# A change to a kernel

A Trainium2 kernel in raw Bass. Each change is traced through the code before it is run; then its result is given, and at the end why.

## The inputs

From the reference program:

~~~python
kernel_name = 'mk_conv_preact_d2_conv_nhwc64_r2_232b6f'
~~~

The reference program's inputs, by name, type and shape:

~~~text
x: float32 [8, 128, 128, 32]
L0_conv_w15: float32 [5, 5, 96, 32]
L0_conv_b15: float32 [32]
L0_conv_w25: float32 [5, 5, 32, 32]
L0_conv_b25: float32 [32]
L0_conv_w13: float32 [3, 3, 96, 32]
L0_conv_b13: float32 [32]
L0_conv_w23: float32 [3, 3, 32, 32]
L0_conv_b23: float32 [32]
L0_conv_w12: float32 [2, 2, 96, 32]
L0_conv_b12: float32 [32]
L0_conv_w22: float32 [2, 2, 32, 32]
L0_conv_b22: float32 [32]
L0_conv_wd1: float32 [3, 3, 32, 32]
L0_conv_bd1: float32 [32]
L0_conv_wd2: float32 [3, 3, 32, 32]
L0_conv_bd2: float32 [32]
L0_conv_wd3: float32 [3, 3, 32, 32]
L0_conv_bd3: float32 [32]
L0_conv_wca: float32 [1, 1, 32, 96]
L0_conv_bca: float32 [96]
L0_conv_wcb: float32 [3, 3, 128, 32]
L0_conv_bcb: float32 [32]
L0_conv_bn_gamma: float32 [32]
L0_conv_bn_beta: float32 [32]
L0_conv_bn_mean: float32 [32]
L0_conv_bn_var: float32 [32]
L0_conv_whf: float32 [1, 1, 96, 32]
L0_conv_bhf: float32 [32]
L1_conv_codebook: float32 [512, 32]
~~~

## The kernel

This version passes the check below. Parts that the changes do not touch are left out, as marked.

~~~python
import numpy as np
import concourse.bass as bass
from concourse import mybir
from concourse.alu_op_type import AluOpType as ALU
from contextlib import ExitStack
ACT = mybir.ActivationFunctionType
F32 = mybir.dt.float32
F32R = mybir.dt.float32r
U32 = mybir.dt.uint32
P = 128
IMAGES, HEIGHT, WIDTH, CH = 8, 128, 128, 32
CODES = 512
ROWS = HEIGHT // 2
COLS = WIDTH // 2
BLK = 4
JN = COLS // BLK
PAD = 2
RP = ROWS + 2 * PAD
HALF = JN // 2
# ... lines 20 to 28 stand in the diff
KST = PARTS * CH + 2
LEAK = 0.3
PRIMED = 1
GN_EPS, BN_EPS = 1e-5, 1e-3
LL, HL, LH, HH = range(4)
BANDS = (LH, HL, HH)
CONVS = {
    "w15": (3, (-2, -1, 0, 1, 2), (-2, -1, 0, 1, 2)),
    "w13": (3, (-1, 0, 1), (-1, 0, 1)),
    "w25": (1, (-2, -1, 0, 1, 2), (-2, -1, 0, 1, 2)),
    "w12": (3, (0, 1), (0, 1)),
    "w23": (1, (-1, 0, 1), (-1, 0, 1)),
    "w22": (1, (0, 1), (0, 1)),
    "wd1": (1, (-2, 0, 2), (-2, 0, 2)),
    "wd2": (1, (-2, 0, 2), (-2, 0, 2)),
    "wd3": (1, (-2, 0, 2), (-2, 0, 2)),
    "wca": (3, (0,), (0,)),
# ... lines 46 to 59 stand in the diff
SLOTS, FIRST = weight_slots()
NW = FIRST["end"]
ORDER = ["w15", "w13", "w25", "w12", "w23", "w22", "wd1", "wd2", "wd3"]
GROUP = {}
# ... lines 64 to 66 left out
for _m in range(3):
    for _h in range(2):
        GROUP["wca", _m, _h] = len(GROUP)
for _n in ("whf", "wcb"):
    for _h in range(2):
        GROUP[_n, _h] = len(GROUP)
NG = len(GROUP)
RING = 4
assert NG % RING == 0
COL = {n: i for i, n in enumerate(["b15", "b13", "b12", "b25", "b23", "b22", "bd1", "bd2", "bd3", "bca0", "bca1",
                                   "bca2", "bcb", "bn_gamma", "bn_beta", "bn_mean", "bn_var", "bhf"])}
# ... lines 78 to 122 stand in the diff
MAKER = {"w25": "w15", "w23": "w13", "w22": "w12", "wd2": "wd1", "wd3": "wd2", "wca": "wd3"}
LEAKY = ORDER
HAS_EDGE = ["w15", "w13", "w12", "wd1", "wd2"]
def last_products():
    seen = {}
    for i, x in enumerate(PLAN):
        if x[0] == "mm":
            key = ("wca", x[3], x[2]) if x[1] == "wca" else (x[1], x[2])
# ... lines 131 to 147 stand in the diff
        def sb(name, shape, dt=F32):
            return ctx.enter_context(nc.sbuf_tensor(name, shape, dt))
        def sem(name):
            return ctx.enter_context(nc.semaphore(name))
# ... lines 152 to 154 left out
        gmean = sb("gmean", [P, P])
# ... lines 156 to 159 left out
        cst = sb("cst", [P, CODES], F32R)
        yh = sb("yh", [P, 2, 2, P], F32R)
        yl = sb("yl", [P, 2, 2, P], F32R)
        yst = sb("yst", [P, 2, BLK, 2, P], F32R)
        xnat = sb("xnat", [P, 2, CW])
        xord = sb("xord", [P, 2, CW])
        xt = sb("xt", [P, 2, 2, 2, 2, ROWS])
        sd = sb("sd", [P, 2, 2, 2, ROWS])
        chigh = xt[:, 0].rearrange("p w j e i -> p (w j e i)").bitcast(F32R)
# ... lines 169 to 175 stand in the diff
        z = sb("z", [P, 2, HALF, ROWS])
        wtmp = z[:, :].rearrange("p e (j s) i -> p e j s i", s=2)
        ync = sb("ync", [P, 2, CW])
        vqc = sb("vqc", [P, 2, CW])
        idx = sb("idx", [P, 2, 16, 8], U32)
        top8 = sb("top8", [P, 4, 8])
        st1 = sb("st1", [P, XCHUNKS, 6])
        st2 = sb("st2", [P, XCHUNKS, 6])
# ... lines 184 to 189 left out
        scale1 = sb("scale1", [P, 1])
        shift1 = sb("shift1", [P, 1])
# ... lines 192 to 202 left out
        ring = [ctx.enter_context(nc.psum_tensor(f"ring{i}", [P, HALF, ROWS], F32)) for i in range(RING)]
        score = [ctx.enter_context(nc.psum_tensor(f"score{i}", [P, CODES], F32)) for i in range(4)]
        s_w = {n: sem(f"s_w_{n}") for n in CONVS}
# ... lines 206 to 209 left out
        s_xT = sem("s_xT")
        s_xord = sem("s_xord")
        s_xev = sem("s_xev")
        s_dwt = sem("s_dwt")
        s_agg = [sem(f"s_agg{i}") for i in range(2)]
        s_mean = [sem(f"s_mean{i}") for i in range(2)]
        s_dev = [sem(f"s_dev{i}") for i in range(2)]
        s_var = [sem(f"s_var{i}") for i in range(2)]
        s_veps = [sem(f"s_veps{i}") for i in range(2)]
# ... lines 219 to 224 stand in the diff
        s_leaky = sem("s_leaky")
# ... lines 226 to 232 stand in the diff
        s_cbs = sem("s_cbs")
        s_bias = sem("s_bias")
        s_parts = sem("s_parts")
        s_yh = sem("s_yh")
# ... lines 237 to 239 left out
        s_idx = sem("s_idx")
        s_yT = sem("s_yT")
        s_yev = sem("s_yev")
# ... lines 243 to 252 left out
        LEAKY_TILE = {"w15": ha, "w13": hb, "w12": ha, "wd1": ha, "wd2": hb, "wd3": ha}
# ... lines 254 to 263 left out
        def own(tile, half, rows=slice(PAD, PAD + ROWS)):
            return tile[:, half * HALF:(half + 1) * HALF, rows]
        def raw(par, slot):
            return bands[par][:, slot // 2, :, slot % 2, :]
        @block.sync
        def _(sp):
            def load(b, k):
                wait(sp, s_xord, XCHUNKS * b + k - 1)
                for e in range(2):
                    sp.dma_start(xnat[e * ROWS:(e + 1) * ROWS, k % 2, :],
                                 xv[b, e, :, k * CW:(k + 1) * CW] if isinstance(b, int) else
                                 xv[bass.ds(b, 1), e, :, k * CW:(k + 1) * CW].rearrange("b i n -> (b i) n")
                                 ).then_inc(s_x[k % 2], 16)
            def store(v, c):
                sp.wait_ge(s_add, PRIMED + XCHUNKS * v + c + 1)
                for e in range(2):
                    sp.dma_start(ov[v, e, :, c * CW:(c + 1) * CW] if isinstance(v, int) else
                                 ov[bass.ds(v, 1), e, :, c * CW:(c + 1) * CW].rearrange("b i n -> (b i) n"),
                                 vqc[e * ROWS:(e + 1) * ROWS, c % 2, :]).then_inc(s_store[c % 2], 16)
            for dst, src in ((idn, ident), (gmean, group_mean), (prm, params), (cb4, codes4), (pmask, part_mask)):
                sp.dma_start(dst[:, :], src[:, :]).then_inc(s_const, 16)
            for k in range(XCHUNKS):
                load(0, k)
            def stack(v, j):
                if j >= 2:
                    wait_apart(sp, s_tile, TILES * v + JTILES * (j - 1), s_passed[2])
                sp.wait_ge(s_yl, JN * v + j + 1)
                for k, part in enumerate((yh, yl, yh)):
                    for g in range(BLK):
# ... lines 293 to 312 stand in the diff
        @block.tensor
        def _(pe):
            def transpose4(dst, src, last):
# ... lines 316 to 336 stand in the diff
            def bias2(v):
                pe.wait_ge(s_neg, v + 1)
                pe.wait_ge(s_cbs, v + 1)
                nc.tensor.matmul(score[2][:, :], factors[:, :], cbs[:, :], start=True, stop=True)\
# ... lines 341 to 378 stand in the diff
                    elif half == 0:
                        pe.wait_ge(s_edge, len(HAS_EDGE) * b + HAS_EDGE.index(MAKER[n]) + 1)
                elif n == "wd1":
                    if kind == 0:
                        pe.wait_ge(s_sum, 2 * b + half + 1)
# ... lines 384 to 396 stand in the diff
                key = ("wca", m, half) if n == "wca" else (n, half)
                first, last = SPAN[key]
                g = GROUP[key]
                if i == first:
                    wait(pe, s_free, NG * b + g - (RING - 1))
                if (n, half, m, kind) not in seen:
                    seen.add((n, half, m, kind))
# ... lines 404 to 413 stand in the diff
                elif i in MAP_DONE:
                    t.then_inc(s_cbmap, 1)
            def body(b, par, conv, quant, nxt):
                seen, v = set(), b - 1
                for i, step in enumerate(PLAN):
                    what = step[0]
# ... lines 420 to 444 stand in the diff
        @block.scalar
        def _(act):
            for n in CONVS:
                hi = min([f for f in FIRST.values() if f > FIRST[n]])
                act.dma_start(w_sb[:, FIRST[n]:hi, :], weights[:, FIRST[n]:hi, :]).then_inc(s_w[n], 16)
            def col(name):
                return prm[:, COL[name]:COL[name] + 1]
            def edge_copy(tiles):
# ... lines 453 to 458 stand in the diff
                bank = ring[g % RING]
                act.wait_ge(s_grp, NG * b + g + 1)
                if n in LEAKY:
                    wait(act, s_leaky, len(LEAKY) * 2 * b + g - 1)
                    nc.scalar.activation(z[:, g % 2], bank[:, :, :], ACT.Identity, bias=col("b" + n[1:]))\
# ... lines 464 to 482 stand in the diff
                    t.then_inc(s_free, 1)
                else:
                    nc.scalar.activation(br[0][:, half * HALF:(half + 1) * HALF, :], bank[:, :, :],
                                         ACT.Identity, bias=bnbh[:, :], scale=bnsh[:, :])
                    t = nc.scalar.activation(br[1][:, half * HALF:(half + 1) * HALF, :], bank[:, :, :],
                                             ACT.Sigmoid, bias=bnb[:, :], scale=bns[:, :])
                    t.then_inc(s_free, 1)
            def high(v, par, j):
                act.wait_ge(s_agg[1], v + 1)
                if j >= 2:
                    act.wait_ge(s_yst[j % 2], STACKED * ((JN // 2) * v + j // 2))
                nc.scalar.copy(yh[:, j % 2], bands[par][:, :, j].rearrange("p w e i -> p w (e i)"))\
                    .then_inc(s_yh, 1)
            def xorder(b, k):
                act.wait_ge(s_x[k % 2], 32 * ((XCHUNKS // 2) * b + k // 2 + 1))
                wait(act, s_xT, XCHUNKS * b + k - 1)
                src = xnat[:, k % 2, :].rearrange("p (j g w c) -> p w j g c", g=4, w=2, c=CH)
                dst = xord[:, k % 2, :].rearrange("p (w j g c) -> p w j g c", w=2, g=4, c=CH)
# ... lines 501 to 538 stand in the diff
                                             ACT.Identity, bias=0.0, scale=scale1[p, :])
                t.then_inc(s_hfw, 1)
            def body(b, par, conv, quant, nxt):
                v = b - 1
                for i, step in enumerate(PLAN):
                    what = step[0]
                    if nxt and i == 0:
                        for k in range(2):
                            xorder(b + 1, k)
                    if quant and what == "mean2":
                        for j in range(2):
                            high(v, 1 - par, j)
                    elif quant and what == "tile":
                        if step[1] % JTILES == JTILES // 2 and step[1] // JTILES + 2 < JN:
                            high(v, 1 - par, step[1] // JTILES + 2)
# ... lines 554 to 583 stand in the diff
            def after(ins, sem, value):
                ins.then_inc(sem, 1)
                dve.wait_ge(sem, value)
            def statistics(which, n, sem, base):
                dve.wait_ge(s_mean[which], n + 1)
                after(nc.vector.tensor_copy(mall[which][:, :], score[0][:, 0:1]), sem, base + 1)
                after(nc.vector.tensor_tensor(dev[which][:, :], mv[which][:, 0:1], mall[which][:, :],
                                              ALU.subtract), sem, base + 2)
                nc.vector.scalar_tensor_tensor(out=vsum[which][:, :], in0=dev[which][:, :],
                                               scalar=dev[which][:, :], in1=mv[which][:, 1:2], op0=ALU.mult,
                                               op1=ALU.add).then_inc(s_dev[which], 1)
            def variance(which, n):
                dve.wait_ge(s_var[which], n + 1)
                nc.vector.tensor_scalar_add(veps[which][:, :], score[1][:, 0:1], GN_EPS).then_inc(s_veps[which], 1)
                dve.wait_ge(s_rstd[which], n + 1)
            NSTEP = 2 * XCHUNKS + 4
            def xchunk(n, par, k):
                base = NSTEP * n + 2 * k
                dve.wait_ge(s_xev, XCHUNKS * n + k + 1)
                slot = xt[:, k % 2]
                nc.vector.bn_stats(st1[:, k, :], slot.rearrange("p w j e i -> p (w j e i)"))
                wait(dve, s_dwt, XCHUNKS * n + k)
                nc.vector.tensor_tensor(sd[:, 0], slot[:, 0], slot[:, 1], ALU.add).then_inc(s_dn, 1)
                nc.vector.tensor_tensor(sd[:, 1], slot[:, 1], slot[:, 0], ALU.subtract).then_inc(s_dn, 1)
                dve.wait_ge(s_dn, base + 2)
                js = slice(2 * k, 2 * k + 2)
                pair = sd[:, :].rearrange("p s j e i -> p e j s i")
                nc.vector.tensor_tensor(bands[par][:, 0, js], pair[:, 0], pair[:, 1], ALU.add)
                nc.vector.tensor_tensor(bands[par][:, 1, js], pair[:, 1], pair[:, 0], ALU.subtract)\
                    .then_inc(s_dwt, 1)
            def aggregate1(n):
                wait_apart(dve, s_dwt, XCHUNKS * (n + 1), s_passed[0])
                nc.vector.bn_aggr(mv[0][:, :], st1[:, :, :]).then_inc(s_agg[0], 1)
            def mean1(n):
# ... lines 618 to 624 stand in the diff
                dve.wait_ge(s_dn, NSTEP * (n + 1))
                nc.vector.tensor_scalar(shift1[:, :], mall[0][:, :], rstd[0][:, :], -2.0, ALU.mult, ALU.mult)\
                    .then_inc(s_norm, 1)
            def leaky(b, n, half):
                g = GROUP[n, half]
                js = slice(half * HALF, (half + 1) * HALF)
                dst = own(LEAKY_TILE[n][0], half) if n in LEAKY_TILE else br[("w25", "w23", "w22").index(n)][:, js, :]
                dve.wait_ge(s_free, NG * b + g + 1)
                nc.vector.scalar_tensor_tensor(out=dst, in0=z[:, g % 2], scalar=LEAK, in1=z[:, g % 2],
                                               op0=ALU.mult, op1=ALU.max).then_inc(s_leaky, 1)
            def branch_sum(b, half):
                js = slice(half * HALF, (half + 1) * HALF)
                dve.wait_ge(s_leaky, len(LEAKY) * 2 * b + GROUP["w22", half] + 1)
                after(nc.vector.tensor_tensor(br[0][:, js, :], br[0][:, js, :], br[1][:, js, :], ALU.add),
                      s_dc, 2 * b + half + 1)
                nc.vector.tensor_tensor(own(hb[0], half), br[0][:, js, :], br[2][:, js, :], ALU.add)\
                    .then_inc(s_sum, 1)
            QSTEP = 1 + 2 + 4 * 4 + 1 + 2 + 1 + 3
            def finish(v, par):
                bn = bands[par]
                part = wtmp[:, :].rearrange("p e j s i -> p s j e i")
                base = QSTEP * v
# ... lines 647 to 653 stand in the diff
                    .then_inc(s_dq, 1)
                nc.vector.scalar_tensor_tensor(out=raw(par, LH), in0=raw(par, LH), scalar=0.25, in1=br[2][:, :, :],
                                               op0=ALU.mult, op1=ALU.add).then_inc(s_band, 1)
                dve.wait_ge(s_dq, base + 3)
                dve.wait_ge(s_band, v + 1)
                for r in range(4):
                    js = slice(r * JN // 4, (r + 1) * JN // 4)
                    at = base + 4 + 4 * r
# ... lines 662 to 665 left out
                    dve.wait_ge(s_dq, at + 1)
# ... lines 667 to 670 left out
                    dve.wait_ge(s_dq, at + 3)
# ... lines 672 to 685 left out
            def bias2(v):
                base = QSTEP * v + 23
                hh, lo, bb = slice(0, 2 * CH), slice(2 * CH, 3 * CH), slice(3 * CH, KST)
                dve.wait_ge(s_cbs, v + 1)
                nc.vector.tensor_copy(cst[hh, :], cbs[hh, :])
                after(nc.vector.tensor_copy(chigh[lo, :], cbs[lo, :]), s_dq, base + 1)
                nc.vector.tensor_tensor(cst[lo, :], cbs[lo, :], chigh[lo, :], ALU.subtract)
                dve.wait_ge(s_bias, v + 1)
                after(nc.vector.tensor_copy(chigh[bb, :], score[2][bb, :]), s_dq, base + 2)
                after(nc.vector.scalar_tensor_tensor(out=brest[bb, :], in0=chigh[bb, :], scalar=pmask[bb, 0:1],
                                                     in1=score[2][bb, :], op0=ALU.mult, op1=ALU.add),
# ... lines 697 to 710 stand in the diff
            def body(b, par, conv, quant, nxt):
                v = b - 1
                if quant:
                    finish(v, 1 - par)
                for i, step in enumerate(PLAN):
                    what = step[0]
                    if quant and what == "mean2":
                        statistics(1, v, s_dq, QSTEP * v + 20)
                    elif quant and what == "var2":
# ... lines 720 to 749 left out
            def col(name):
                return prm[:, COL[name]:COL[name] + 1]
            nc.vector.tensor_scalar_add(bnv[:, :], col("bn_var"), BN_EPS).then_inc(s_bnv, 1)
# ... lines 753 to 759 left out
            nc.vector.tensor_scalar_mul(bhfh[:, :], col("bhf"), 0.5).then_inc(s_bn, 1)
# ... lines 761 to 767 left out
        def _(pool):
            def rsqrt(dst, src, done):
                nc.gpsimd.tensor_tensor(dst[:, :], src[:, :], power[:, :], ALU.pow).then_inc(done, 1)
            def norm(which, n):
                pool.wait_ge(s_veps[which], n + 1)
                rsqrt(rstd[which], veps[which], s_rstd[which])
            def gather(v, t):
                c, k = t // CTILES, t % CTILES
                if k == 0:
                    pool.wait_ge(s_store[c % 2], PRIMED + 32 * ((XCHUNKS // 2) * v + c // 2))
                wait_apart(pool, s_idx, TILES * v + t + 1, s_passed[1])
# ... lines 779 to 782 left out
            def low(v, par, j):
                pool.wait_ge(s_yh, JN * v + j + 1)
                nc.gpsimd.tensor_tensor(yl[:, j % 2], bands[par][:, :, j].rearrange("p w e i -> p w (e i)"),
                                        yh[:, j % 2], ALU.subtract).then_inc(s_yl, 1)
            def add(v, c):
                pool.wait_ge(s_yev, XCHUNKS * v + c + 1)
                pool.wait_ge(s_gather[c % 2], 256 * ((XCHUNKS // 2) * v + c // 2 + 1))
                nc.gpsimd.tensor_tensor(vqc[:, c % 2, :], vqc[:, c % 2, :], ync[:, c % 2, :], ALU.add)\
                    .then_inc(s_add, 1)
            def attend(b, m):
                for half in range(2):
                    js = slice(half * HALF, (half + 1) * HALF)
                    pool.wait_ge(s_free, NG * b + GROUP["wca", m, half] + 1)
                    nc.gpsimd.tensor_tensor(own(hf[m][0], half), own(hf[m][0], half), br[m][:, js, :], ALU.mult)\
                        .then_inc(s_phf, 1)
            def body(b, par, conv, quant, nxt):
                v = b - 1
                for i, step in enumerate(PLAN):
                    what = step[0]
# ... lines 802 to 806 left out
                    elif quant and what == "tile":
                        t = step[1]
                        if t % JTILES == JTILES // 2 and t // JTILES + 2 < JN:
                            low(v, 1 - par, t // JTILES + 2)
                        gather(v, t)
                        if t % CTILES == 5 and t > CTILES:
                            add(v, t // CTILES - 1)
                    elif nxt and what == "var1":
                        norm(0, b + 1)
                    elif conv and what == "mm":
                        for m in range(3):
                            if SPAN["wca", m, 1][1] == i:
                                attend(b, m)
                        if quant and SPAN["wca", 2, 1][1] == i:
                            add(v, XCHUNKS - 1)
                if quant and not conv:
                    add(v, XCHUNKS - 1)
# ... lines 824 to 830 stand in the diff
            pool.wait_ge(s_zero, 1)
            pool.wait_ge(s_bnv, 1)
            rsqrt(bnr, bnv, s_bnr)
            norm(0, 0)
# ... lines 835 to 855 stand in the diff
    from concourse.bass_utils import run_bass_kernel_spmd
    nc = bacc.Bacc("TRN2", target_bir_lowering=False, num_devices=1)
    a = {k.replace("L0_conv_", ""): np.ascontiguousarray(v) for k, v in inputs.items()}
    weights = np.concatenate([block_matrices(a[n], n) for n in CONVS], axis=1)
    bca = a["bca"].reshape(3, CH)
    a.update(bca0=bca[0], bca1=bca[1], bca2=bca[2])
    params = np.stack([np.tile(a[n], BLK) for n in COL], axis=1)
# ... lines 863 to 881 left out
~~~

## The check

Each version is built for the chip and then run in the instruction-level simulator with its race detector on. The run must end, and the outputs must be finite and agree with the reference within bounds. A version can fail by a data race, a semaphore race, a deadlock, NaN or inf, wrong values, a read of memory that it has not written, or a refusal by the build. The simulator fills memory that was never written with NaN and refuses most reads of bytes that still belong to an earlier tile.

## Change 1, to the kernel above

~~~diff
--- before.py
+++ after.py
@@ -20,9 +20,11 @@
 MAP = JN * ROWS
 XCHUNKS = 8
 CW = WIDTH // XCHUNKS * CH
+SIDE_LL = 3
 TILES = WIDTH
 JTILES = TILES // JN
 CTILES = TILES // XCHUNKS
+XTURN = 12
 BANKS = 4
 PARTS = 3
 STACKED = 16 * PARTS * BLK
@@ -46,14 +48,24 @@
     "wcb": (4, (-1, 0, 1), (-1, 0, 1)),
     "whf": (3, (0,), (0,)),
 }
-ONE_BY_ONE = ("wca", "whf")
+OWN, EDGE, LEFT, RIGHT = range(4)
+KINDS = {"w15": (OWN, EDGE), "w13": (OWN, LEFT, RIGHT), "w25": (OWN, EDGE), "w12": (OWN, RIGHT),
+         "w23": (OWN, EDGE), "w22": (OWN, EDGE), "wd1": (OWN, EDGE), "wd2": (OWN, EDGE), "wd3": (OWN, EDGE),
+         "wca": (OWN,), "wcb": (OWN, LEFT, RIGHT), "whf": (OWN,)}
+PACKED = {"w23": ((-1, False), (0, True)), "w22": ((0, True),)}
+def row_offsets(name, kind):
+    if kind == EDGE and name in PACKED:
+        return [off for off, _ in PACKED[name]]
+    return CONVS[name][1]
+def maps_of(name, kind):
+    return range(CONVS[name][0] if kind in (OWN, EDGE) else 1)
 def weight_slots():
     slots, first = {}, {}
-    for name, (maps, rows, _) in CONVS.items():
+    for name in CONVS:
         first[name] = len(slots)
-        for m in range(maps):
-            for kind in range(1 if name in ONE_BY_ONE else 2):
-                for ky in range(len(rows)):
+        for kind in KINDS[name]:
+            for m in maps_of(name, kind):
+                for ky in range(len(row_offsets(name, kind))):
                     slots[name, m, kind, ky] = len(slots)
     first["end"] = len(slots)
     return slots, first
@@ -78,45 +90,45 @@
 def make_plan():
     plan = []
     for n in ORDER:
-        maps, rows, _ = CONVS[n]
-        for kind in range(2):
+        for kind in KINDS[n]:
             for half in range(2):
-                for m in range(maps):
-                    for ky in range(len(rows)):
+                for m in maps_of(n, kind):
+                    for ky in range(len(row_offsets(n, kind))):
                         plan.append(("mm", n, half, m, kind, ky))
     for m in range(3):
         for half in range(2):
-            plan.append(("mm", "wca", half, m, 0, 0))
-    lead = 34
+            plan.append(("mm", "wca", half, m, OWN, 0))
+    for m in range(4):
+        if m == 3:
+            plan += [("mm", "whf", half, 2, OWN, 0) for half in range(2)]
+        for half in range(2):
+            for ky in range(3):
+                plan.append(("mm", "wcb", half, m, OWN, ky))
+        if m in (1, 2):
+            plan += [("mm", "whf", half, m - 1, OWN, 0) for half in range(2)]
+        plan.append(("cbmap", m))
+    for kind in (LEFT, RIGHT):
+        for half in range(2):
+            for ky in range(3):
+                plan.append(("mm", "wcb", half, 0, kind, ky))
+    lead, rear = 34, 30
     at = {lead: [("mean2",)], lead + 4: [("var2",)], lead + 8: [("bias2",)]}
-    steps = [x for c in range(XCHUNKS)
-             for x in [("ychunk", c)] + [("tile", t) for t in range(c * CTILES, (c + 1) * CTILES)]]
-    places = [i for i in range(lead + 12, len(plan) - 6)
-              if not (plan[i][1] in ("w22", "wd1", "wd2", "wd3") and plan[i][4] == 1)]
+    steps = []
+    for c in range(XCHUNKS):
+        steps.append(("ychunk", c))
+        for t in range(CTILES):
+            if t == XTURN:
+                steps.append(("xchunk", c))
+            steps.append(("tile", c * CTILES + t))
+    places = [i for i in range(lead + 12, len(plan) - rear)
+              if not (plan[i][1] in ("w22", "wd1", "wd2", "wd3") and plan[i][4] != OWN)]
     for k, x in enumerate(steps):
         at.setdefault(places[k * len(places) // len(steps)], []).append(x)
+    at.setdefault(len(plan) - rear, []).append(("mean1",))
+    at.setdefault(len(plan) - rear + 4, []).append(("var1",))
     out = []
     for i, x in enumerate(plan):
         out += at.get(i, [])
-        out.append(x)
-    cb = []
-    for m in range(4):
-        if m == 3:
-            cb += [("mm", "whf", half, 2, 0, 0) for half in range(2)]
-        for kind in range(2):
-            for half in range(2):
-                for ky in range(3):
-                    cb.append(("mm", "wcb", half, m, kind, ky))
-        if m in (1, 2):
-            cb += [("mm", "whf", half, m - 1, 0, 0) for half in range(2)]
-        cb.append(("cbmap", m))
-    for i, x in enumerate(cb):
-        if i % 2 == 0 and i // 2 < XCHUNKS:
-            out.append(("xchunk", i // 2))
-        if i == 26:
-            out.append(("mean1",))
-        if i == 30:
-            out.append(("var1",))
         out.append(x)
     return out
 PLAN = make_plan()
@@ -131,17 +143,29 @@
             seen.setdefault(key, []).append(i)
     return {k: (v[0], v[-1]) for k, v in seen.items()}
 SPAN = last_products()
-MAP_DONE = [max(j for j in range(i) if PLAN[j][0] == "mm") for i, x in enumerate(PLAN) if x[0] == "cbmap"][:3]
+MAP_DONE = [max(j for j in range(i) if PLAN[j][0] == "mm") for i, x in enumerate(PLAN) if x[0] == "cbmap"]
 EDGES = ((slice(0, P // 2), slice(1, JN), slice(0, JN - 1)),
          (slice(P // 2, P), slice(0, JN - 1), slice(1, JN)))
+SIDES = ((0, slice(P - CH, P), slice(0, JN - 1), slice(1, JN)),
+         (1, slice(0, CH), slice(1, JN), slice(0, JN - 1)))
 def wait(eng, sem, value):
     if not isinstance(value, int) or value > 0:
         eng.wait_ge(sem, value)
 def wait_apart(eng, sem, value, passed):
     wait(eng, sem, value)
     eng.sem_inc(passed, 1)
-def unit(c, t=None):
-    return (CTILES + 1) * c + (0 if t is None else 1 + t)
+def y_turn(c):
+    return (CTILES + 2) * c
+def x_turn(c):
+    return y_turn(c) + 1 + XTURN
+def tile_turn(t):
+    c, k = divmod(t, CTILES)
+    return y_turn(c) + 1 + k + (k >= XTURN)
+MEAN_TURN = y_turn(XCHUNKS)
+VAR_TURN = MEAN_TURN + 1
+TURNS = {x_turn(c): ("x", c) for c in range(XCHUNKS)}
+TURNS.update({y_turn(c): ("y", c) for c in range(XCHUNKS)})
+TURNS.update({tile_turn(t): ("tile", t) for t in range(TILES)})
 def conv_vq_kernel(nc, x, weights, params, codes4, codebook, ident, group_mean, part_mask, out):
     ctx = ExitStack()
     with ctx:
@@ -169,7 +193,8 @@
         brest = sd[:, :].rearrange("p s j e i -> p (s j e i)")
         bands = [sb(f"bands{i}", [P, 2, JN, 2, ROWS]) for i in range(2)]
         hf = [[sb(f"hf{m}{k}", [P, JN, RP]) for k in range(2)] for m in range(3)]
-        lln = [sb(f"lln{k}", [P, JN, RP]) for k in range(2)]
+        lln = sb("lln", [P, JN, RP])
+        side = [sb(f"side{k}", [P, JN, RP]) for k in range(2)]
         ha = [sb(f"ha{k}", [P, JN, RP]) for k in range(2)]
         hb = [sb(f"hb{k}", [P, JN, RP]) for k in range(2)]
         br = [sb(f"br{m}", [P, JN, ROWS]) for m in range(3)]
@@ -219,6 +244,7 @@
         s_rstd = [sem(f"s_rstd{i}") for i in range(2)]
         s_norm = sem("s_norm")
         s_lln = sem("s_lln")
+        s_side = sem("s_side")
         s_hfw = sem("s_hfw")
         s_grp = sem("s_grp")
         s_free = sem("s_free")
@@ -226,7 +252,7 @@
         s_edge = sem("s_edge")
         s_sum = sem("s_sum")
         s_phf = sem("s_phf")
-        s_pedge = sem("s_pedge")
+        s_pside = sem("s_pside")
         s_cbmap = sem("s_cbmap")
         s_band = sem("s_band")
         s_neg = sem("s_neg")
@@ -293,20 +319,19 @@
                         sp.dma_start(yst[k * CH:(k + 1) * CH, j % 2, g].bitcast(F32),
                                      part[g * CH:(g + 1) * CH, j % 2].bitcast(F32)).then_inc(s_yst[j % 2], 16)
             def body(b, par, conv, quant, nxt):
+                early = 4 if quant else XCHUNKS
                 if nxt:
-                    for k in range(2):
+                    for k in range(early):
                         load(b + 1, k)
                 if quant:
                     for j in range(JN):
                         stack(b - 1, j)
                         if j >= 4 and j % 2 == 0:
                             store(b - 1, j // 2 - 2)
-                    store(b - 1, XCHUNKS - 2)
-                if nxt:
-                    for k in range(2, XCHUNKS):
-                        load(b + 1, k)
-                if quant:
-                    store(b - 1, XCHUNKS - 1)
+                        if nxt and j % 2 and early <= j // 2 + 3 < XCHUNKS:
+                            load(b + 1, j // 2 + 3)
+                    for c in range(XCHUNKS - 2, XCHUNKS):
+                        store(b - 1, c)
             rounds(sp, body)
             for i in range(2):
                 sp.wait_ge(s_store[i], PRIMED + 32 * (XCHUNKS // 2) * IMAGES)
@@ -316,21 +341,29 @@
                 for n in range(4):
                     t = nc.tensor.transpose(dst[:, n * P:(n + 1) * P], src(n), idn[:, :])
                 t.then_inc(last, 1)
-            def xchunk(b, k):
+            def bank_free(v, u, quant, nxt):
+                u -= BANKS
+                while u >= 0:
+                    what, k = TURNS[u]
+                    if what == "x" and nxt:
+                        pe.wait_ge(s_xev, XCHUNKS * (v + 2) + k + 1)
+                        return
+                    if what == "y" and quant:
+                        pe.wait_ge(s_yev, XCHUNKS * v + k + 1)
+                        return
+                    if what == "tile" and quant:
+                        pe.wait_ge(s_idx, TILES * v + k + 1)
+                        return
+                    u -= BANKS
+                if quant:
+                    pe.wait_ge(s_parts, v + 1)
+            def xchunk(b, k, bank):
                 pe.wait_ge(s_xord, XCHUNKS * b + k + 1)
-                if k == 0:
-                    wait(pe, s_veps[0], b)
-                if k >= 4:
-                    pe.wait_ge(s_xev, XCHUNKS * b + k - 3)
-                else:
-                    wait(pe, s_idx, TILES * (b - 1))
-                transpose4(score[k % 4], lambda n: xord[:, k % 2, n * P:(n + 1) * P], s_xT)
-            def combine(which, src, col, ready, n, done):
+                transpose4(score[bank], lambda n: xord[:, k % 2, n * P:(n + 1) * P], s_xT)
+            def combine(which, src, bank, ready, n, done):
                 pe.wait_ge(ready, n + 1)
-                nc.tensor.matmul(score[col][:, 0:1], gmean[:, :], src, start=True, stop=True).then_inc(done, 1)
+                nc.tensor.matmul(score[bank][:, 0:1], gmean[:, :], src, start=True, stop=True).then_inc(done, 1)
             def mean(which, n):
-                if which == 0:
-                    pe.wait_ge(s_xev, XCHUNKS * (n + 1))
                 combine(which, mv[which][:, 0:1], 0, s_agg[which], n, s_mean[which])
             def var(which, n):
                 combine(which, vsum[which][:, :], 1, s_dev[which], n, s_var[which])
@@ -341,38 +374,30 @@
                     .then_inc(s_bias, 1)
             def yview(par, wp, j):
                 return bands[par][:, wp, j].rearrange("p e i -> p (e i)")
-            def bank_free(v, u):
-                if u < BANKS:
-                    pe.wait_ge(s_parts, v + 1)
-                    return
-                c, t = divmod(u - BANKS, CTILES + 1)
-                if t == 0:
-                    pe.wait_ge(s_yev, XCHUNKS * v + c + 1)
-                else:
-                    pe.wait_ge(s_idx, TILES * v + CTILES * c + t)
             def ychunk(v, par, c):
-                bank_free(v, unit(c))
-                transpose4(score[unit(c) % BANKS], lambda n: yview(par, n % 2, 2 * c + n // 2), s_yT)
+                transpose4(score[y_turn(c) % BANKS], lambda n: yview(par, n % 2, 2 * c + n // 2), s_yT)
             def tile(v, t):
-                c, j = t // CTILES, t // JTILES
-                u = unit(c, t % CTILES)
-                bank_free(v, u)
+                j = t // JTILES
                 if t % JTILES == 0:
                     pe.wait_ge(s_yst[j % 2], STACKED * ((JN // 2) * v + j // 2 + 1))
                 wp, g = t % JTILES // BLK, t % BLK
-                nc.tensor.matmul(score[u % BANKS][:, :], yst[0:KST, j % 2, g, wp], cst[0:KST, :],
+                nc.tensor.matmul(score[tile_turn(t) % BANKS][:, :], yst[0:KST, j % 2, g, wp], cst[0:KST, :],
                                  start=True, stop=True).then_inc(s_tile, 1)
-            def sources(n, m):
-                if n in ("w15", "w13", "w12"):
-                    return hf[m]
+            def source(n, m, kind):
+                if kind in (LEFT, RIGHT):
+                    return side[kind - LEFT]
+                if n == "wcb" and m == 0:
+                    return lln
                 if n == "wcb":
-                    return lln if m == 0 else hf[m - 1]
-                if n == "whf":
-                    return hf[m]
-                return {"w25": ha, "w23": hb, "w22": ha, "wd1": hb, "wd2": ha, "wd3": hb, "wca": ha}[n]
-            def inputs_ready(b, n, half, m, kind, new):
+                    return hf[m - 1][0]
+                if n in ("w15", "w13", "w12", "whf"):
+                    return hf[m][kind]
+                return {"w25": ha, "w23": hb, "w22": ha, "wd1": hb, "wd2": ha, "wd3": hb, "wca": ha}[n][kind]
+            def inputs_ready(b, n, half, m, kind):
                 if n == "w15" and half == 0:
                     pe.wait_ge(s_hfw, 6 * b + (m + 1 if kind == 0 else m + 4))
+                elif n == "w13" and kind == LEFT and half == 0:
+                    pe.wait_ge(s_side, b + 1)
                 elif n in MAKER and m == 0:
                     if kind == 0:
                         pe.wait_ge(s_leaky, len(LEAKY) * 2 * b + GROUP[MAKER[n], half] + 1)
@@ -384,13 +409,14 @@
                     elif half == 0:
                         pe.wait_ge(s_yedge, b + 1)
                 elif n == "wcb":
-                    if m == 0:
-                        if half == 0 and kind == 0:
+                    if kind != OWN:
+                        if kind == LEFT and half == 0:
+                            pe.wait_ge(s_pside, b + 1)
+                    elif m == 0:
+                        if half == 0:
                             pe.wait_ge(s_lln, b + 1)
-                    elif kind == 0:
+                    else:
                         pe.wait_ge(s_phf, 6 * b + 2 * (m - 1) + half + 1)
-                    elif half == 0:
-                        pe.wait_ge(s_pedge, 3 * b + m)
                 elif n == "whf" and m == 2:
                     pe.wait_ge(s_phf, 6 * b + 2 * m + half + 1)
             def product(i, b, n, half, m, kind, ky, seen):
@@ -404,10 +430,10 @@
                     if isinstance(b, int) and b == 0 and ("w", n) not in seen:
                         seen.add(("w", n))
                         pe.wait_ge(s_w[n], 16)
-                    inputs_ready(b, n, half, m, kind, seen)
-                di = CONVS[n][1][ky]
+                    inputs_ready(b, n, half, m, kind)
+                di = row_offsets(n, kind)[ky]
                 t = nc.tensor.matmul(ring[g % RING][:, :, :], w_sb[:, SLOTS[n, m, kind, ky], :],
-                                     own(sources(n, m)[kind], half, slice(PAD + di, PAD + di + ROWS)),
+                                     own(source(n, m, kind), half, slice(PAD + di, PAD + di + ROWS)),
                                      start=(i == first), stop=(i == last))
                 if i == last:
                     t.then_inc(s_grp, 1)
@@ -420,25 +446,34 @@
                     if what == "mm" and conv:
                         product(i, b, *step[1:], seen)
                     elif quant and what == "mean2":
+                        wait(pe, s_veps[0], b + 1 if conv else b)
+                        wait(pe, s_idx, TILES * v)
                         mean(1, v)
                     elif quant and what == "var2":
                         var(1, v)
                     elif quant and what == "bias2":
                         bias2(v)
                     elif quant and what == "ychunk":
+                        bank_free(v, y_turn(step[1]), quant, nxt)
                         ychunk(v, 1 - par, step[1])
                     elif quant and what == "tile":
+                        bank_free(v, tile_turn(step[1]), quant, nxt)
                         tile(v, step[1])
                     elif nxt and what == "xchunk":
-                        xchunk(b + 1, step[1])
+                        bank_free(v, x_turn(step[1]), quant, nxt)
+                        xchunk(b + 1, step[1], x_turn(step[1]) % BANKS)
                     elif nxt and what == "mean1":
+                        if quant:
+                            pe.wait_ge(s_idx, TILES * (v + 1))
                         mean(0, b + 1)
                     elif nxt and what == "var1":
                         var(0, b + 1)
             pe.wait_ge(s_const, 16 * 5)
             pe.wait_ge(s_init, 1)
             for k in range(XCHUNKS):
-                xchunk(0, k)
+                if k >= BANKS:
+                    pe.wait_ge(s_xev, k - BANKS + 1)
+                xchunk(0, k, k % BANKS)
             mean(0, 0)
             var(0, 0)
             rounds(pe, body)
@@ -453,6 +488,16 @@
                 for p, src, dst in EDGES:
                     t = nc.scalar.copy(tiles[1][p, dst, PAD:PAD + ROWS], tiles[0][p, src, PAD:PAD + ROWS])
                 return t
+            def packed_copy(tiles, both):
+                near = (0, 3) if both else (0,)
+                for group in near:
+                    src, dst = EDGES[group // 2][1:]
+                    for shift in range(2):
+                        to = abs(group - shift)
+                        t = nc.scalar.copy(tiles[1][to * CH:(to + 1) * CH, dst, PAD:PAD + ROWS],
+                                           tiles[0][group * CH:(group + 1) * CH, src,
+                                                    PAD + shift:PAD + shift + ROWS])
+                return t
             def evacuate(b, key):
                 g = GROUP[key]
                 n, half = key[0], key[-1]
@@ -464,19 +509,23 @@
                         .then_inc(s_free, 1)
                     if half == 1 and n in HAS_EDGE:
                         act.wait_ge(s_leaky, len(LEAKY) * 2 * b + g + 1)
-                        edge_copy(LEAKY_TILE[n]).then_inc(s_edge, 1)
+                        fill = packed_copy(LEAKY_TILE[n], n == "w13") if n in ("w13", "w12") else \
+                            edge_copy(LEAKY_TILE[n])
+                        fill.then_inc(s_edge, 1)
                     if half == 1 and n == "w22":
                         act.wait_ge(s_sum, 2 * b + 2)
                         edge_copy(hb).then_inc(s_yedge, 1)
                 elif n == "wca":
                     m = key[1]
-                    t = nc.scalar.activation(br[m][:, half * HALF:(half + 1) * HALF, :], bank[:, :, :],
-                                             ACT.Sigmoid, bias=col(f"bca{m}"))
-                    t.then_inc(s_free, 1)
+                    nc.scalar.activation(br[m][:, half * HALF:(half + 1) * HALF, :], bank[:, :, :],
+                                         ACT.Sigmoid, bias=col(f"bca{m}")).then_inc(s_free, 1)
                     if m == 2 and half == 1:
                         for k in range(3):
                             act.wait_ge(s_phf, 6 * b + 2 * k + 2)
-                            edge_copy(hf[k]).then_inc(s_pedge, 1)
+                            for to, near, src, dst in SIDES:
+                                t = nc.scalar.copy(side[to][k * CH:(k + 1) * CH, dst, PAD:PAD + ROWS],
+                                                   hf[k][0][near, src, PAD:PAD + ROWS])
+                        t.then_inc(s_pside, 1)
                 elif n == "whf":
                     t = nc.scalar.activation(br[2][:, half * HALF:(half + 1) * HALF, :], bank[:, :, :],
                                              ACT.Identity, bias=bhfh[:, :], scale=0.5)
@@ -501,38 +550,39 @@
                 for w in range(2):
                     t = nc.scalar.copy(dst[:, w], src[:, w])
                 t.then_inc(s_xord, 1)
-            def xcopy(b, k):
+            def xcopy(b, k, bank):
                 if k + 2 < XCHUNKS:
                     xorder(b, k + 2)
                 act.wait_ge(s_xT, XCHUNKS * b + k + 1)
                 wait(act, s_dwt, XCHUNKS * b + k - 1)
-                nc.scalar.copy(xt[:, k % 2].rearrange("p w j e i -> p (w j e i)"), score[k % 4][:, :])\
+                nc.scalar.copy(xt[:, k % 2].rearrange("p w j e i -> p (w j e i)"), score[bank][:, :])\
                     .then_inc(s_xev, 1)
             def ycopy(v, c):
                 act.wait_ge(s_yT, XCHUNKS * v + c + 1)
                 act.wait_ge(s_add, PRIMED + XCHUNKS * v + max(c - 1, 0))
                 dst = ync[:, c % 2, :].rearrange("p (j g w c) -> p j w g c", g=4, w=2, c=CH)
-                src = score[unit(c) % BANKS][:, :].rearrange("p (j w g c) -> p j w g c", g=4, w=2, c=CH)
+                src = score[y_turn(c) % BANKS][:, :].rearrange("p (j w g c) -> p j w g c", g=4, w=2, c=CH)
                 for j in range(2):
                     t = nc.scalar.copy(dst[:, j], src[:, j])
                 t.then_inc(s_yev, 1)
             def normal_ll(n, par):
                 act.wait_ge(s_norm, n + 1)
-                wait(act, s_cbmap, 3 * (n - 1) + 1)
-                src = raw(par, LL)
-                nc.scalar.activation(lln[0][:, :, PAD:PAD + ROWS], src, ACT.Identity, bias=shift1[:, :],
-                                     scale=scale1[:, :])
-                for p, s, d in EDGES:
-                    t = nc.scalar.activation(lln[1][p, d, PAD:PAD + ROWS], src[p, s], ACT.Identity,
-                                             bias=shift1[p, :], scale=scale1[p, :])
-                t.then_inc(s_lln, 1)
+                wait(act, s_cbmap, 4 * (n - 1) + 1)
+                nc.scalar.activation(lln[:, :, PAD:PAD + ROWS], raw(par, LL), ACT.Identity, bias=shift1[:, :],
+                                     scale=scale1[:, :]).then_inc(s_lln, 1)
             def normal_own(n, par, m):
-                if m < 2:
-                    wait(act, s_cbmap, 3 * (n - 1) + m + 2)
-                else:
-                    wait(act, s_grp, NG * n)
+                wait(act, s_cbmap, 4 * (n - 1) + m + 2)
                 nc.scalar.activation(hf[m][0][:, :, PAD:PAD + ROWS], raw(par, BANDS[m]), ACT.Identity,
                                      bias=0.0, scale=scale1[:, :]).then_inc(s_hfw, 1)
+            def normal_side(n, par):
+                for to, near, src, dst in SIDES:
+                    for q in range(4):
+                        band = raw(par, LL if q == SIDE_LL else BANDS[q])
+                        t = nc.scalar.activation(side[to][q * CH:(q + 1) * CH, dst, PAD:PAD + ROWS],
+                                                 band[near, src], ACT.Identity,
+                                                 bias=shift1[near, :] if q == SIDE_LL else 0.0,
+                                                 scale=scale1[near, :])
+                t.then_inc(s_side, 1)
             def normal_edge(n, par, m):
                 for p, s, d in EDGES:
                     t = nc.scalar.activation(hf[m][1][p, d, PAD:PAD + ROWS], raw(par, BANDS[m])[p, s],
@@ -554,30 +604,31 @@
                     elif quant and what == "ychunk":
                         ycopy(v, step[1])
                     elif nxt and what == "xchunk":
-                        xcopy(b + 1, step[1])
-                    elif nxt and what == "cbmap" and step[1] == 2:
+                        xcopy(b + 1, step[1], x_turn(step[1]) % BANKS)
+                    elif nxt and what == "cbmap" and step[1] == 3:
                         normal_ll(b + 1, 1 - par)
-                        normal_own(b + 1, 1 - par, 0)
-                        normal_own(b + 1, 1 - par, 1)
+                        for m in range(3):
+                            normal_own(b + 1, 1 - par, m)
                     elif conv and what == "mm":
                         for key, (_, last) in SPAN.items():
                             if last == i:
                                 evacuate(b, key)
                 if nxt:
-                    normal_own(b + 1, 1 - par, 2)
                     for m in range(3):
                         normal_edge(b + 1, 1 - par, m)
+                    normal_side(b + 1, 1 - par)
             act.wait_ge(s_zero, 1)
             act.wait_ge(s_bn, 1)
             for k in range(2):
                 xorder(0, k)
             for k in range(XCHUNKS):
-                xcopy(0, k)
+                xcopy(0, k, k % BANKS)
             normal_ll(0, 0)
             for m in range(3):
                 normal_own(0, 0, m)
             for m in range(3):
                 normal_edge(0, 0, m)
+            normal_side(0, 0)
             rounds(act, body)
         @block.vector
         def _(dve):
@@ -618,7 +669,7 @@
                 statistics(0, n, s_dn, NSTEP * n + 2 * XCHUNKS)
             def var1(n, par):
                 variance(0, n)
-                wait(dve, s_hfw, 6 * n)
+                wait(dve, s_side, n)
                 nc.vector.tensor_scalar_mul(scale1[:, :], rstd[0][:, :], 0.5).then_inc(s_dn, 1)
                 nc.vector.tensor_scalar(resid[par][:, :], rstd[0][:, :], 0.25, 0.25, ALU.mult, ALU.add)\
                     .then_inc(s_dn, 1)
@@ -647,7 +698,7 @@
                 dve.wait_ge(s_free, NG * (v + 1))
                 after(nc.vector.tensor_tensor(br[0][:, :, :], br[0][:, :, :], br[1][:, :, :], ALU.mult),
                       s_dq, base + 1)
-                dve.wait_ge(s_hfw, 6 * v + 6)
+                dve.wait_ge(s_side, v + 1)
                 nc.vector.scalar_tensor_tensor(out=raw(par, LL), in0=raw(par, LL), scalar=0.25, in1=br[0][:, :, :],
                                                op0=ALU.mult, op1=ALU.add).then_inc(s_dq, 1)
                 nc.vector.tensor_scalar(bn[:, :, :, 1], bn[:, :, :, 1], resid[par][:, :], None, ALU.mult)\
@@ -697,14 +748,14 @@
                       s_dq, base + 3)
                 nc.vector.tensor_copy(cst[bb, :], brest[bb, :]).then_inc(s_parts, 1)
             def maximum(v, t):
-                u = unit(t // CTILES, t % CTILES)
+                u = tile_turn(t)
                 if t % CTILES == 0:
                     c = t // CTILES
                     dve.wait_ge(s_add, PRIMED + XCHUNKS * v + max(c - 1, 0))
                 wait_apart(dve, s_tile, TILES * v + t + 1, s_passed[0])
                 nc.vector.max(top8[:, t % 4, :], score[u % BANKS][:, :]).then_inc(s_top, 1)
             def index(v, t):
-                u = unit(t // CTILES, t % CTILES)
+                u = tile_turn(t)
                 wait_apart(dve, s_top, TILES * v + t + 1, s_passed[0])
                 nc.vector.max_index(idx[:, t // CTILES % 2, t % CTILES, :], top8[:, t % 4, :],
                                     score[u % BANKS][:, :]).then_inc(s_idx, 1)
@@ -824,7 +875,7 @@
             for counter in (s_add, *s_store):
                 pool.sem_inc(counter, PRIMED)
             nc.gpsimd.memset(power[:, :], -0.5)
-            tiles = [t for pair in (*hf, lln, ha, hb) for t in pair]
+            tiles = [t for pair in (*hf, (lln,), side, ha, hb) for t in pair]
             for t in tiles:
                 last = nc.gpsimd.memset(t[:, :, :], 0.0)
             last.then_inc(s_zero, 1)
@@ -835,21 +886,37 @@
             rounds(pool, body)
     return nc
 def block_matrices(w, name):
-    maps, rows, cols = CONVS[name]
+    rows, cols = CONVS[name][1:]
     n = FIRST[name]
     out = np.zeros((BLK, CH, len([k for k in SLOTS if k[0] == name]), BLK, CH), w.dtype)
     for (conv, m, kind, ky), slot in SLOTS.items():
         if conv != name:
             continue
         for g in range(BLK):
-            at = g if kind == 0 else (g + BLK if g < BLK // 2 else g - BLK)
+            row, src = rows[ky], m
+            if kind == OWN:
+                at = g
+            elif kind == EDGE and name in PACKED:
+                row, both = PACKED[name][ky]
+                at = BLK if g < BLK // 2 else -1
+                if g in (1, 2):
+                    row += 1
+                    if not both:
+                        continue
+            elif kind == EDGE:
+                at = g + BLK if g < BLK // 2 else g - BLK
+            else:
+                at = -1 if kind == LEFT else BLK
+                src = {"wcb": {SIDE_LL: 0, 0: 1, 1: 2, 2: 3}}.get(name, {0: 0, 1: 1, 2: 2}).get(g)
+                if src is None:
+                    continue
             for to in range(BLK):
                 if at - to in cols:
-                    kx = cols.index(at - to)
+                    tap = w[rows.index(row), cols.index(at - to)]
                     if name == "wca":
-                        out[g, :, slot - n, to, :] = w[ky, kx, :, m * CH:(m + 1) * CH]
+                        out[g, :, slot - n, to, :] = tap[:, src * CH:(src + 1) * CH]
                     else:
-                        out[g, :, slot - n, to, :] = w[ky, kx, m * CH:(m + 1) * CH, :]
+                        out[g, :, slot - n, to, :] = tap[src * CH:(src + 1) * CH, :]
     return out.reshape(P, -1, P)
 def kernel(**inputs):
     import concourse.bacc as bacc
~~~

### Trace

1. The diff, in order.
- Constants: `SIDE_LL = 3` and `XTURN = 12`. `KINDS`, `PACKED`, `row_offsets` and `maps_of` replace `ONE_BY_ONE` and renumber the slots of `w_sb`.
- `make_plan`: wcb, whf and cbmap move into `plan`; xchunk is interleaved with tiles; `rear = 30`.
- `MAP_DONE` has four entries; `SIDES` is added; turn functions replace `unit`.
- SBUF: `lln` becomes one tile and two `side` tiles appear. Semaphores: `s_side` is added and `s_pside` replaces `s_pedge`.
- SP: x loads are spread over the stack loop.
- PE: new `bank_free`, bank argument of `xchunk`, `source`, and waits before mean2 and mean1.
- ACT: `packed_copy`, side copies, `xcopy` bank, `normal_side`, and cbmap thresholds of 4 per image.
- DVE: `s_side` waits and `tile_turn`. Pool: only the memset list. Host: `block_matrices`.

2. Space. Slots before: 30+18+10+12+6+4+18+3+24+3 = 128. After: 30+15+10+8+5+3+18+3+18+3 = 113, which is 15*512 = 7680 bytes less per partition. The tiles grow by one [P,16,68] fp32, 4352 bytes. The net is a saving, so no space refusal arises.

3. Turns. `y_turn(c)` = 18c, and tiles k=0..11 take 18c+1..18c+12. `x_turn(c)` = 18c+13, and k=12..15 take 18c+14..18c+17. `steps` appends in the same order. Does `bank_free` name the right previous user? In round 0 with nxt only, turn 13 finds tiles at 9, 5 and 1, skips them and does not wait. Score[1] last held var(0,0). PE has passed `s_hfw`, which follows `s_norm`, `s_rstd` and `s_veps`, so that read is over. Turn 49 steps back to 13 and waits for `s_xev` 8*1+0+1 = 9, the copy of chunk 0 of image 1. In a quant round, turn 13 waits for the idx of the tile at turn 9. These close.

4. Can `mean` on score[0] meet a live tile? mean1 waits for `s_idx` 128*(v+1), and `s_agg` covers every x copy. mean2 waits for `s_veps[0]` b+1 (b in the last round, where eight images give 8). This closes by `wait(pe, s_veps[0], b + 1 if conv else b)` together with `wait(pe, s_idx, TILES * v)`, which covers the previous round's tiles in the last round too.

5. Image b+1 and image b-1 share `bands[1 - par]`. Does xchunk c overwrite j=2c, 2c+1 before the quantiser has read them?
- PE reads them in ychunk c, earlier on PE. The Trainium skill's "TensorE: Matmul & The Clock Gate" states that matmuls complete in program order. DVE waits for `s_xev`, which follows `s_xT`.
- ACT's `high(2c+1)` comes before that `xcopy` on ACT.
- Pool's `low(2c+1)` feeds `s_yl`, the stack DMA and `s_yst`, which PE waits for before tile 16c+8, ahead of the xchunk at k=12.

The overwrite is ordered. `chigh` (xt[:,0]) closes likewise: turn 13 waits for an index that DVE issues after bias2.

6. SP loads. With quant, loads 0..3 come first, and loads 4, 5, 6, 7 follow j=3, 5, 7, 9. Load 4 waits for xorder(2), done in xcopy(0) before tile 12. stack(3) needs `s_tile` 16 and low(3) at tile 12. xcopy(2), after tile 43, needs load 4, long available. Load 7 at j=9 needs stack(9), tile 64 and xorder(5) after tile 59; it is wanted after tile 91. There is no cycle.

7. cbmap increments. `elif i in MAP_DONE` loses an increment if the product is also a group's last. The preceding products are wcb m=0 ky=2, whf m=0, whf m=1, and wcb m=3 ky=2. whf ends with m=2, before wcb m=3, and wcb ends in RIGHT. None is a last product, so four increments per image hold.

8. Side tiles. Who writes them before w13 LEFT? `normal_side` does, through `pe.wait_ge(s_side, b + 1)`. The refill after wca waits for `s_phf`, and wcb LEFT waits for `s_pside`. The zero memset covers the borders. Partition starts are 0, 32, 64 and 96. This closes.

9. Pool's body did not change. It still has `if quant and SPAN["wca", 2, 1][1] == i: add(v, XCHUNKS - 1)`. Do the gathers of chunk 7 still come before that point? The plan length is needed: w15 60, w13 18+12 = 30, w25 20, w12 12+4 = 16, w23 6+4 = 10, w22 4+2 = 6, wd1..wd3 36, total 178. wca occupies 178..183, so product ("wca", 2, 1) is item 183. The rest is 7+9+9+9+12 = 46, giving length 230.

10. `places` runs over range(46, 200) minus 2 (w22 EDGE) and 18 (wd EDGE), so 154-20 = 134 places. `steps` has 8+128+8 = 144. Items 184..199 are the last 16 places, indices 118..133. Step k lands at index k*134//144. k=126 (ychunk 7) gives 117, item 183, just before the last wca product. k=127 (tile 112) gives 118, item 184, after it. All sixteen tiles 112..127 therefore follow item 183 in `PLAN`. In the old plan, places ended six items before the end of wca, so all tiles came first.

11. What does Pool wait for at item 183 of round b=1, v=0? `add(0, 7)` waits for `s_yev` 8, which ACT can deliver, then for `s_gather[1]` at 256*(0+3+1) = 1024. Chunks 1, 3, 5 and 7 feed `s_gather[1]`. Lines 779 to 782 of `gather` are left out, but `add(v, 0)` at tile 21 asks for 256 when only chunk 0's sixteen gathers exist on its semaphore, so each chunk gives 256. With chunks 1, 3 and 5 issued the value is 768. Chunk 7's gathers come from Pool at tiles 112..127, later in the same Pool stream. Pool waits for DMAs it would only issue afterwards.

12. Can another engine raise `s_gather`? The printed SP and ACT code does not, and gather belongs to Pool. Is the branch skipped? Rounds with conv and quant exist for eight images with a one-image lag. So Pool stops. Then `s_add` stops, SP's last stores never run, and var1 for image 2 gets no `s_rstd`.

13. Ranking. Round 0 is ordered by steps 3, 7 and 8, and nothing printed in round 1 breaks earlier. The certain fault is the self-wait in Pool at `add(v, XCHUNKS - 1)`, independent of schedule. The forecast is a deadlock in the first round that both convolves and quantises.

Verdict before the run: it deadlocks (chance of passing: 3 in 100).

### Result

The version deadlocked.

~~~text
DeadlockException: Deadlock detected!
simulate(): machine quiescent with 26 timeline(s) still parked — deadlock:
  Core 0: PL waits for an instruction of its own.
  The program has branches, so an instruction said to be still to come may never run.
  Core 0: PL is stuck at I-12326 (TensorTensor, kernel.py:841): s_gather1 (Sem159) is 768 and must be >= 1024. PL I-11517 (DMACopy, kernel.py:831) adds 16 on each pass of its loop, and PL is stuck in that loop at I-12326; 255 more instructions would add to it.
  Core 0: SP is stuck at I-15005 (FusedRegOps, just before kernel.py:306): s_add (Sem160) is 7 and must be >= 8. PL I-11567 (TensorTensor, kernel.py:841) adds 1 on each pass of its loop, and PL is stuck in that loop at I-12326; 31 more instructions would add to it.
  Core 0: DVE is stuck at I-8210 (EventSemaphore, just befor
~~~

## Trying a fix

Steps 9 to 11 found this: PL's own wait is `add(v, XCHUNKS - 1)` at item 183, with `s_gather1` at 768 against 1024. SP's `s_add` 7 against 8 follows. The last add must come after tile 127; the end of Pool's body supplies that for every quantising round.

~~~diff
--- before.py
+++ after.py
@@ -869,7 +869,5 @@
                             if SPAN["wca", m, 1][1] == i:
                                 attend(b, m)
-                        if quant and SPAN["wca", 2, 1][1] == i:
-                            add(v, XCHUNKS - 1)
-                if quant and not conv:
+                if quant:
                     add(v, XCHUNKS - 1)
             for counter in (s_add, *s_store):
~~~

By the body's end Pool has issued chunk 7's gathers, so 1024 can be reached, and each round still makes eight adds. Pool's `norm(0, b + 1)` now precedes the last add and does not depend on it. The next round's copies and gathers still wait for that add or its store. The risk is the left-out DVE body: a last index issued late would meet PE's new wait at mean1. Later rounds are untested, yet space is unchanged. Chance of passing: 77 in 100.

The patched version passed the check.

The run confirms that 1024 is reached once the last add follows all of chunk 7's gathers, and that the left-out DVE lines, the stated risk, cause no deadlock; it was not run on a chip. The patch cures the fault with `if quant:`. It gives up the last add's place before `norm(0, b + 1)`. Directly after `gather(v, t)` for tile 127 would also serve by the printed code, untried.

## Why change 1 failed

A wait placed in an engine's stream may count only work that can be issued without passing that wait. Pool's trigger was tied to the last wca product, not to the last tile. In the passing kernel `range(lead + 12, len(plan) - 6)` ran over a plan that ended with wca, so every tile preceded the trigger.

A chip would hang too (not run): by the code, Pool waits for DMAs later in its own stream.

The trace in hindsight. The forecast of a deadlock was right. Steps 9 to 11 decided it and hold. Recounted, 113 slots, 230 items, 134 places and indices 117 and 118 are right. The message bears out step 11's 256 per chunk, inferred because the gather lines are left out, and step 12's claim, resting on the unprinted `rounds`, that such a round runs. Step 12 foresaw the stuck stores but did not trace the missing `add(0, 6)`, tied to tile 117, behind the first one. The patched version passes with every other line of the change in place, which agrees with the closings of steps 3 to 8 in the simulator.

To carry over. When a plan is reordered so that work moves past a fixed position, check each unchanged consumer tied to that position: everything its wait counts must already have been issued earlier on the same engine's stream, or be work of another engine that can finish before that consumer has run.
